# A change to a kernel

A Trainium2 kernel in raw Bass. Each change is traced through the code before it is run; then its result is given, and at the end why.

## The inputs

From the reference program:

~~~python
kernel_name = 'mk_seq_postln_d1_jaxref_r8_7190a7'
_drawn_inputs = setup_inputs
def setup_inputs(seed: int=0):
    np.random.seed(seed)
    _w = jnp.asarray
    def _L0_attn_setup():
        import jax, jax.numpy as jnp
        import numpy as np
        B, T, C, H = (2, 256, 128, 16)
        R = 32
        LORA_SCALE = 0.5
        HD = C // H
        def lora_linear(x, w, b, la, lb):
            return x @ w.T + b + LORA_SCALE * (x @ la.T @ lb.T)
        key = jax.random.key(seed)
        ks = jax.random.split(key, 8)
        std = 0.02
        return {'x': jax.random.normal(ks[0], (B, T, C), jnp.float32), 'w_attn': jax.random.normal(ks[1], (3 * C, C), jnp.float32) * std, 'b_attn': jnp.zeros((3 * C,), jnp.float32), 'la_attn': jax.random.normal(ks[2], (R, C), jnp.float32) * std, 'lb_attn': jax.random.normal(ks[3], (3 * C, R), jnp.float32) * std, 'w_proj': jax.random.normal(ks[4], (C, C), jnp.float32) * std, 'b_proj': jnp.zeros((C,), jnp.float32), 'la_proj': jax.random.normal(ks[5], (R, C), jnp.float32) * std, 'lb_proj': jax.random.normal(ks[6], (C, R), jnp.float32) * std}
    _L0_attn_in = _L0_attn_setup()
    def _L0_ffn_setup():
        import jax, jax.numpy as jnp
        import numpy as np
        NUM_EXPERTS = 8
        TOP_K = 2
        B, T, D, F = (4, 256, 128, 352)
        key = jax.random.key(seed)
        ks = jax.random.split(key, 5)
        return {'x': jax.random.normal(ks[0], (B, T, D), dtype=jnp.float32), 'router_w': jax.random.normal(ks[1], (D, NUM_EXPERTS), dtype=jnp.float32) * 0.02, 'gate_proj': jax.random.normal(ks[2], (NUM_EXPERTS, D, F), dtype=jnp.float32) * 0.02, 'up_proj': jax.random.normal(ks[3], (NUM_EXPERTS, D, F), dtype=jnp.float32) * 0.02, 'down_proj': jax.random.normal(ks[4], (NUM_EXPERTS, F, D), dtype=jnp.float32) * 0.02}
    _L0_ffn_in = _L0_ffn_setup()
    _d = {'L0_attn_x': _L0_attn_in['x'], 'L0_attn_w_attn': _L0_attn_in['w_attn'], 'L0_attn_b_attn': _L0_attn_in['b_attn'], 'L0_attn_la_attn': _L0_attn_in['la_attn'], 'L0_attn_lb_attn': _L0_attn_in['lb_attn'], 'L0_attn_w_proj': _L0_attn_in['w_proj'], 'L0_attn_b_proj': _L0_attn_in['b_proj'], 'L0_attn_la_proj': _L0_attn_in['la_proj'], 'L0_attn_lb_proj': _L0_attn_in['lb_proj'], 'L0_ffn_router_w': _L0_ffn_in['router_w'], 'L0_ffn_gate_proj': _L0_ffn_in['gate_proj'], 'L0_ffn_up_proj': _L0_ffn_in['up_proj'], 'L0_ffn_down_proj': _L0_ffn_in['down_proj']}
    _x0 = _d['L0_attn_x']
    _d['L0_attn_x'] = jax.random.normal(jax.random.fold_in(jax.random.key(seed), 1), (4, 512, 128), dtype=_x0.dtype)
    del _x0
    return _d
def setup_inputs(seed=0):
    import zlib
    import numpy as np
    out = dict(_drawn_inputs(seed))
    spreads = {'L0_attn_b_attn': (0.0, 0.398), 'L0_attn_b_proj': (0.0, 0.1)}
    factors = {'L0_attn_w_attn': 8.0,
     'L0_attn_la_attn': 8.0,
     'L0_attn_lb_attn': 8.0,
     'L0_attn_la_proj': 8.0,
     'L0_attn_lb_proj': 8.0,
     'L0_ffn_router_w': 8.0,
     'L0_ffn_gate_proj': 8.0,
     'L0_ffn_up_proj': 8.0,
     'L0_ffn_down_proj': 8.0}
    for name, (base, spread) in spreads.items():
        noise = np.random.default_rng([zlib.crc32(name.encode()), seed]).standard_normal(out[name].shape)
        drawn = base * np.exp(spread * noise) if base else spread * noise
        out[name] = jnp.asarray(drawn.astype(out[name].dtype))
    for name, factor in factors.items():
        out[name] = (out[name] * factor).astype(out[name].dtype)
    return out
~~~

## The kernel

This version passes the check below. Parts that the changes do not touch are left out, as marked.

~~~python
from contextlib import ExitStack
import math
import concourse.bass as bass
from concourse import mybir
ALU = mybir.AluOpType
ACT = mybir.ActivationFunctionType
F32 = mybir.dt.float32
BF16 = mybir.dt.bfloat16
I32 = mybir.dt.int32
U32 = mybir.dt.uint32
AX_X = mybir.AxisListType.X
P = 128
# ... lines 13 to 18 left out
):
    B, T, C = x.shape
# ... lines 21 to 24 left out
    SCALE = float(D) ** -0.5
    EPS = 1e-5
    NEG = -3.0e38
    E = router_w.shape[1]
    F = gate_proj.shape[2]
    TOKENS = B * T
    NT = TOKENS // P
    TB = T // P
    HQ = 4
# ... lines 34 to 39 left out
    HALF = P // 2
# ... lines 41 to 43 left out
    REGION = TOKENS + 2 * P
    MAX_TILES = TOKENS // P
    ET = (2 * TOKENS + E * (P - 1)) // P
    def sure_tiles(batches):
        return -(-(2 * batches * T - E * (P - 1)) // P)
# ... lines 49 to 59 stand in the diff
    chosen = chosen_scratch.rearrange("(j b p t) c -> j b p t c", j=2, b=B, p=P)
    with ExitStack() as ctx:
        def sb(name, shape, dt=F32):
            return ctx.enter_context(nc.sbuf_tensor(name, shape, dt))
        def pb(name, shape, dt=F32):
            return ctx.enter_context(nc.psum_tensor(name, shape, dt))
        def sem(name):
            return ctx.enter_context(nc.semaphore(name))
        X = sb("X", [P, NT, C])
# ... lines 69 to 82 left out
        before = sb("before", [P, P], BF16)
# ... lines 84 to 97 left out
        EARLY = 8 * T
        early = sb("early", [P, EARLY])
# ... lines 100 to 102 left out
        def reuse(*shape):
            n = 1
            for extent in shape:
                n *= extent
            flat = early[:, early_taken[0]:early_taken[0] + n]
            early_taken[0] += n
            assert early_taken[0] <= EARLY
            names = "abcd"[:len(shape)]
            return flat.rearrange(f"p ({' '.join(names)}) -> p {' '.join(names)}",
                                  **{name: extent for name, extent in zip(names[1:], shape[1:])})
# ... lines 113 to 118 left out
        MAX_ROWS = PARTS * (HQ // 2) * HB
# ... lines 120 to 126 left out
        Y = reuse(TB, C)
        yT = reuse(T)
        XR = reuse(TB, C)
        stats = sb("stats", [P, TB, 6])
        mv2 = sb("mv2", [P, B, TB, 2])
        veps2 = sb("veps2", [P, B, TB])
        rstd2 = sb("rstd2", [P, B, TB])
# ... lines 134 to 140 left out
        x1T = reuse(T)
        rows = sb("rows", [P, 2, 2, TB, ROW])
        numbers = sb("numbers", [P, 2, NT], I32)
# ... lines 144 to 158 left out
        over = reuse(E, MAX_TILES)
        counts = sb("counts", [P, PHASES, E])
# ... lines 161 to 167 left out
        euler = sb("euler", [P, TB])
        lower = sb("lower", [P, LISTS, LISTS])
        products = reuse(LISTS, LISTS)
        ends = sb("ends", [P, LISTS])
# ... lines 172 to 177 stand in the diff
        expert_of = sb("expert_of", [P, ET], I32)
        row_of = sb("row_of", [P, ET], I32)
        fill_f = sb("fill_f", [P, E])
        fill_row = sb("fill_row", [P, E], I32)
        region_f = sb("region_f", [P, E])
        fill = sb("fill", [P, 2, ROW])
# ... lines 184 to 188 left out
        early_parts, late_parts = parts_in(early[:, 0:2 * PARTS * T]), parts_in(down_flat[:, 0:2 * PARTS * T])
# ... lines 190 to 203 left out
        xg, ys = old_stacks(Qs, ET, ROW), old_stacks(Ks, ET, C)
        back_halves = [stack[:, QPB * (B - 1):G].rearrange("p g c t -> p (g c t)").bitcast(F32)
                       .rearrange("p (b j t c) -> p b j t c", b=B // 2, j=2, t=TB) for stack in (Qs, Ks)]
        def back(b, j, t0=0, t1=TB):
            return back_halves[b % 2][:, b // 2, j, t0:t1]
# ... lines 209 to 214 stand in the diff
        x_loaded = [sem(f"x_loaded{b}") for b in range(B)]
        consts_ready, ident_ready, ident0, mask_ready = sem("consts_ready"), sem("ident_ready"), sem("ident0"), sem("mask_ready")
        ones_ready, masks_loaded = sem("ones_ready"), sem("masks_loaded")
# ... lines 218 to 237 left out
        xb_ready, lists_ready = sem("xb_ready"), sem("lists_ready")
        fT_full, fT_out, proj_full = sem("fT_full"), sem("fT_out"), sem("proj_full")
        dchain = sem("dchain")
        stats_ready, veps_ready, rstd_ready = sem("stats_ready"), sem("veps_ready"), sem("rstd_ready")
# ... lines 242 to 248 left out
        tables_ready = [sem(f"tables_ready{p}") for p in range(PHASES)]
        counted = sem("counted")
        experts_loaded = sem("experts_loaded")
        xg_loaded = [sem(f"xg_loaded{i}") for i in range(RING)]
        xgT_full, xgT_ready = sem("xgT_full"), sem("xgT_ready")
        gate_full, gu_full, silu_done, h_ready = sem("gate_full"), sem("gu_full"), sem("silu_done"), sem("h_ready")
        weights_ready, y_full, ys_ready = sem("weights_ready"), sem("y_full"), sem("ys_ready")
# ... lines 256 to 262 stand in the diff
        NU = len(S_UNITS)
        MASKED_FROM = G - 2
        def q_slot(g, u):
# ... lines 266 to 268 left out
        def s_view(n, i, at):
            return slot[n][:, :].rearrange("p (c k) -> p c k", c=2)[:, :, at:at + (i + 1) * HALF]
        def t_view(u, n):
            kb, _, heads = T_UNITS[u]
            return slot[n][:, :].rearrange("p (a c k) -> p a c k", a=2, k=[512, 512, 256, 128][kb])[:, :, 0:heads // 2, 0:PW[kb]]
        def p_view(par, kb):
            return Pt[:, par, POFF[kb]:POFF[kb] + HQ * PW[kb]].rearrange("p (h q) -> p h q", h=HQ)
        def number_column(b, j):
            return rows[:, b % 2, j, :, C:C + 1].rearrange("p t a -> p (t a)").bitcast(I32)
# ... lines 278 to 299 left out
        def free_rows(a):
            return slice(HALF * a + PRODUCTS, HALF * a + PRODUCTS + BLOCK * PARTS, BLOCK)
        def clear_stacks(eng, b):
            for stack in (Qs, Ks):
                last = eng.memset(stack[:, QPB * b:QPB * (b + 1)].rearrange("p g c t -> p (g c t)").bitcast(I32), 0)
            last.then_inc(cleared[b], 1)
        FIRST_RESULTS = 6
        def expert_steps(step):
            for s in range(ET + 1):
# ... lines 309 to 311 left out
        def _(sp):
            sp.dma_start(X[:, 0:TB, :], x_tiles[:, 0:TB, :]).then_inc(x_loaded[0], 16)
# ... lines 314 to 316 left out
            for b in range(1, B):
                sp.dma_start(X[:, b * TB:(b + 1) * TB, :], x_tiles[:, b * TB:(b + 1) * TB, :]).then_inc(x_loaded[b], 16)
# ... lines 319 to 365 left out
            for g in range(6, G):
                store_maxrows(g)
                if g == 6 + E // 2:
# ... lines 369 to 374 stand in the diff
                ring = j % RING
                at = first_row(j)
                if j >= RING:
                    sp.wait_ge(xg_loaded[ring], 16 * (j // RING))
                sp.dma_start(xg[:, j, :], rows_scratch[bass.ds(at, P), :]).then_inc(xg_loaded[ring], 16)
# ... lines 380 to 383 left out
            for j in range(TILES_FROM[1]):
# ... lines 385 to 387 left out
            for j in range(TILES_FROM[1], TILES_FROM[2] - E // 2):
                load_rows(j)
            sp.wait_ge(fills_ready, 1)
            for e in range(E):
                if e % 2 == 0:
                    load_rows(TILES_FROM[2] - E // 2 + e // 2)
                at = sp.value_load(fill_row[0:1, e:e + 1], min_val=e * REGION, max_val=e * REGION + TOKENS)
                sp.dma_start(rows_scratch[bass.ds(at, 2 * P), :].rearrange("(p a) c -> p (a c)", a=2),
                             fill[:, :, :].rearrange("p a c -> p (a c)")).then_inc(filled, 16)
# ... lines 397 to 399 left out
            for j in range(TILES_FROM[2], ET):
                load_rows(j)
            for j in range(OLD_TILES - RING, OLD_TILES):
                sp.wait_ge(y_scattered[j % RING], 16 * (j // RING + 1))
            for b in range(B - 1):
# ... lines 405 to 420 stand in the diff
            pool.dma_start(RW[:, :], router_w).then_inc(rw_loaded, 16)
            pool.memset(identf[:, :], 0.0).then_inc(ident0, 1)
            pool.memset(pick[:, :], 0.0).then_inc(ident0, 1)
            pool.memset(tri[:, :], 0.0).then_inc(ident0, 1)
            pool.wait_ge(ident0, 3)
            pool.affine_select(out=identf[:, :], in_=identf[:, :], compare_op=ALU.not_equal, fill=1.0,
                               base=0, pattern=[[-1, P]], channel_multiplier=1).then_inc(ident_ready, 1)
            middle = pick[:, HALF:2 * HALF]
            pool.affine_select(out=middle, in_=middle, compare_op=ALU.not_equal, fill=1.0,
                               base=0, pattern=[[-1, HALF]], channel_multiplier=1).then_inc(ident0, 1)
            pool.wait_ge(ident0, 4)
            pool.affine_select(out=middle, in_=middle, compare_op=ALU.not_equal, fill=1.0,
                               base=-HALF, pattern=[[-1, HALF]], channel_multiplier=1).then_inc(consts_ready, 1)
            upper = tri[0:HALF, :]
            pool.affine_select(out=upper, in_=upper, compare_op=ALU.is_ge, fill=NEG,
                               base=0, pattern=[[-1, P]], channel_multiplier=1).then_inc(mask_ready, 1)
            pool.wait_ge(ident_ready, 1)
            pool.tensor_copy(identb[:, :], identf[:, :]).then_inc(consts_ready, 1)
            for h in range(2):
                other = slice(HALF * (1 - h), HALF * (2 - h))
# ... lines 441 to 445 left out
            pool.affine_select(out=upper, in_=upper, compare_op=ALU.is_ge, fill=NEG,
                               base=-HALF, pattern=[[1, P]], channel_multiplier=-1).then_inc(mask_ready, 1)
            pool.memset(ones_rows[:, :].bitcast(I32), ONE_ONE).then_inc(ones_ready, 1)
# ... lines 449 to 464 left out
            pool.affine_select(out=before[:, :], in_=onesb[:, :], compare_op=ALU.is_gt, fill=0.0,
                               base=0, pattern=[[1, P]], channel_multiplier=-1)
            pool.iota(lanes[:, :, :], pattern=[[0, TB], [1, E]], base=0, channel_multiplier=0,
                      allow_small_or_imprecise_dtypes=True)
            pool.iota(numbers[:, :, :].rearrange("p j (b t) -> p j b t", b=B), pattern=[[TOKENS, 2], [T, B], [1, TB]], base=0,
                      channel_multiplier=TB)
# ... lines 471 to 476 stand in the diff
            pool.memset(lower[:, :, :], 1.0).then_inc(ident0, 1)
            pool.wait_ge(ident0, 7)
            pool.affine_select(out=lower[:, :, :], in_=lower[:, :, :], compare_op=ALU.is_ge, fill=0.0,
                               base=0, pattern=[[1, LISTS], [-1, LISTS]], channel_multiplier=0)
            pool.memset(fill[:, :, :], 0.0).then_inc(ident0, 1)
            pool.wait_ge(ident0, 8)
            pool.memset(fill[:, :, C:C + 1].bitcast(I32), NO_ROW).then_inc(lists_ready, 1)
# ... lines 484 to 487 left out
            def add_bias(b):
                pool.wait_ge(xT_full, b + 1)
                for t in range(b * TB, (b + 1) * TB):
                    last = pool.tensor_tensor(X[:, t, :], X[:, t, :], bp_rows[:, :], ALU.add)
                last.then_inc(xb_ready, 1)
            def value_bias(b):
                pool.wait_ge(values_out, b + 1)
                for t in range(TB):
                    last = pool.tensor_tensor(V9[:, QPB * b:QPB * (b + 1), t, :, 0:D],
                                              values[:, b, t * C:(t + 1) * C].rearrange("p (i h d) -> p i h d", i=QPB, h=HQ),
                                              bv_rows[:, :].rearrange("p (i h d) -> p i h d", i=QPB, h=HQ), ALU.add)
                last.then_inc(v_out, 1)
            def late_rests(n):
                b, s = 2 + n // 2, n % 2
                pool.wait_ge(qk_out, n + 1)
                pool.tensor_tensor(qk[:, b - 2, s, :], qk[:, b - 2, s, :], parts[b][:, s, 0, :], ALU.subtract).then_inc(late_rest, 1)
            def split_max(g):
# ... lines 505 to 512 left out
                pool.tensor_tensor(r, m, p[0], ALU.subtract).then_inc(mchain, 1)
# ... lines 514 to 516 left out
                pool.tensor_tensor(p[2], r, p[1], ALU.subtract).then_inc(mparts_ready, 1)
            def select(g, kb):
                pool.wait_ge(exp_done, NU * g + [2, 4, 5, 6][kb])
                v = p_view(g % 2, kb)[:, :, 0:P]
                pool.affine_select(out=v, in_=v, compare_op=ALU.is_ge, fill=0.0, base=0,
                                   pattern=[[0, HQ], [1, P]], channel_multiplier=-1).then_inc(selected, 1)
            def inverse_deviation(b):
                pool.wait_ge(stats_ready, b + 1)
                pool.tensor_scalar(veps[:, :], mv[:, :, 1], EPS, None, ALU.add).then_inc(veps_ready, 1)
                pool.wait_ge(veps_ready, b + 1)
                pool.tensor_tensor(rstd[:, :], veps[:, :], minus_half[:, :], ALU.pow).then_inc(rstd_ready, 1)
            def number_rows(b):
# ... lines 529 to 534 left out
                pool.tensor_copy(X[:, b * TB:(b + 1) * TB, :], rows[:, b % 2, 0, :, 0:C]).then_inc(numbered, 1)
# ... lines 536 to 543 left out
            def gates(b):
                first, second = (rows[:, b % 2, j, :, C + 1] for j in range(2))
# ... lines 546 to 551 left out
                pool.tensor_scalar(gap[:, :], egap[:, :], 1.0, None, ALU.add).then_inc(gate_chain, 1)
# ... lines 553 to 555 left out
                pool.tensor_tensor(second, first, egap[:, :], ALU.mult).then_inc(gates_done, 1)
# ... lines 557 to 647 left out
            pool.wait_ge(exp_done, NU * G)
            scatter_rows(B - 2, 3)
            for tile in range(4):
                pool.wait_ge(gate_full, tile + 1)
# ... lines 652 to 657 stand in the diff
                pool.indirect_dma_start(chosen_scratch, bass.IndirectOffsetOnAxis(xg[:, j, C:C + 1].bitcast(U32), 0),
                                        ys[:, j, :], None, bounds_check=2 * TOKENS - 1,
                                        oob_is_err=False).then_inc(y_scattered[ring], 16)
            inverse_deviation(B - 1)
# ... lines 662 to 669 left out
            scatter_rows(B - 1, 1)
            at = FIRST_RESULTS + 2
            for n, rows_ in ((0, (2,)), (1, (3, 4)), (2, (5,)), (3, (6, 7))):
                pool.wait_ge(ys_ready, at + n)
# ... lines 674 to 693 stand in the diff
        @block.scalar
        def _(act):
            act.dma_start(LB[:, 3, :], lb_proj).then_inc(lb_loaded, 16)
            for s in range(2):
# ... lines 698 to 727 left out
            copy_high(0, 0, slot[0][:, 0:T])
            copy_high(0, 1, slot[0][:, T:2 * T])
            copy_high(1, 0, slot[2][:, 0:T])
            copy_high(1, 1, slot[2][:, T:2 * T])
            copy_values(0, slot[1][:, T:2 * T])
            copy_values(1, slot[1][:, 0:T])
# ... lines 734 to 816 left out
            def silu(s):
# ... lines 818 to 821 left out
                act.activation(sg[:, two, :], slot[two][:, 0:NFC * P], ACT.Silu).then_inc(silu_done, 1)
            def weigh(j):
                act.wait_ge(y_full, j + 1)
                act.activation(ys[:, j, :], pvo[:, 0:C], ACT.Copy, scale=xg[:, j, C + 1:C + 2]).then_inc(ys_ready, 1)
            def expert_step(s):
                if s == 6:
                    copy_scores(B - 1)
                if s < ET:
# ... lines 830 to 835 left out
                    copy_x1(B - 1)
                if s >= 1:
                    weigh(s - 1)
# ... lines 839 to 856 stand in the diff
            def link(instruction):
                instruction.then_inc(dchain, 1)
                chain[0] += 1
                dve.wait_ge(dchain, chain[0])
# ... lines 861 to 864 left out
            dve.tensor_scalar(lbT[:, :, :].rearrange("r j p -> r (j p)"), slot[1][0:LORA_R, 0:T], LORA_SCALE, None,
                              ALU.mult).then_inc(weights_out, 1)
            dve.wait_ge(weights_full, 2)
            for j in range(2):
                for _, _, n0, n1 in PIECES:
                    last = dve.tensor_copy(WTf[:, j, n0:n1].rearrange("p (a d g) -> p a d g", a=2, d=D),
                                           slot[2][:, j * C + n0:j * C + n1].rearrange("p (g a d) -> p a d g", a=2, d=D))
            last.then_inc(first_weights, 1)
            for j in range(2):
                dve.tensor_copy(WT[:, j, :].rearrange("p (a d g) -> p a d g", a=2, d=D),
                                slot[2][:, j * C:(j + 1) * C].rearrange("p (g a d) -> p a d g", a=2, d=D))
            dve.tensor_copy(WT[:, 2, :], slot[2][:, 2 * C:3 * C]).then_inc(weights_out, 1)
            def split(b, s, out):
                high, mid, low = (parts[b][:, s, e, :] for e in range(PARTS))
                dve.wait_ge(high_out[s], b + 1)
                dve.scalar_tensor_tensor(out=out, in0=slot[2 * b][:, s * T:(s + 1) * T], scalar=(bqk if b else bqkf)[:, s:s + 1], in1=high,
                                         op0=ALU.add, op1=ALU.subtract).then_inc(split_rest, 1)
# ... lines 882 to 884 left out
                dve.tensor_tensor(low, out, mid, ALU.subtract).then_inc(low_out[s], 1)
# ... lines 886 to 888 left out
            def late_lows(n):
                b, s = 2 + n // 2, n % 2
                dve.wait_ge(late_mid, n + 1)
                dve.tensor_tensor(parts[b][:, s, 2, :], qk[:, b - 2, s, :], parts[b][:, s, 1, :], ALU.subtract).then_inc(low_out[s], 1)
            def row_max(g, u):
# ... lines 894 to 896 left out
                for i, at in S_UNITS[u]:
                    last = dve.tensor_reduce(negm[:, g % 2, :, i], s_view(q_slot(g, u), i, at), AX_X, ALU.max, negate=True)
                last.then_inc(max_done, 1)
            def normalize(g):
# ... lines 901 to 905 left out
                dve.tensor_tensor(Y[:, :, i * HQ * D:(i + 1) * HQ * D].rearrange("p t (h d) -> p t h d", h=HQ), v[:, :, :, 0:D],
                                  rl[:, :, :].rearrange("p t (h a) -> p t h a", a=1).broadcast_to([P, TB, HQ, D]),
                                  ALU.mult).then_inc(y_done, 1)
            def statistics(src, mean_variance, t0=0, t1=TB):
                for t in range(t0, t1):
                    last = dve.bn_stats(stats[:, t, :], src[:, t, :])
                link(last)
                for t in range(t0, t1):
                    last = dve.bn_aggr(mean_variance[:, t, :], stats[:, t, :])
                last.then_inc(stats_ready, 1)
            def residual(b):
                dve.wait_ge(xb_ready, b + 1)
                dve.wait_ge(proj_full, b + 1)
                dve.tensor_tensor(XR[:, :, :].rearrange("p t c -> p (t c)"), bank(b),
                                  X[:, b * TB:(b + 1) * TB, :].rearrange("p t c -> p (t c)"), ALU.add).then_inc(residual_done, 1)
            def deviations(b):
                dve.wait_ge(residual_done, b + 1)
                statistics(XR, mv)
            def shift_mean(b):
                dve.wait_ge(rstd_ready, b + 1)
                dve.scalar_tensor_tensor(out=shift1[:, :], in0=mv[:, :, 0], scalar=-1.0, in1=rstd[:, :],
                                         op0=ALU.mult, op1=ALU.mult).then_inc(shift1_ready, 1)
            def choose_two(b):
# ... lines 929 to 931 left out
                link(last)
                for t in range(TB):
                    last = dve.max_index(topi[:, t, :], top[:, t, :], sc[:, t, :])
                dve.tensor_tensor(gap[:, :], top[:, :, 1], top[:, :, 0], ALU.subtract).then_inc(gap_ready, 1)
                link(last)
            def mark_chosen(b):
                link(dve.tensor_copy(topf[:, :, :].rearrange("p j t -> p t j"), topi[:, :, 0:2]))
                for j in range(2):
                    last = dve.tensor_tensor(hot[:, j], lanes[:, :, :],
                                             topf[:, j, :].rearrange("p (t a) -> p t a", a=1).broadcast_to([P, TB, E]), ALU.is_equal)
                link(last)
                link(dve.tensor_tensor(hots[:, :, :], hot[:, 0], hot[:, 1], ALU.add))
                with nc.allow_low_precision(reason="counts up to four are exact in bf16"):
                    dve.tensor_reduce(hot_sum[:, :], hots[:, :, :].rearrange("p t e -> p e t"), AX_X, ALU.add).then_inc(hot_ready, 1)
# ... lines 946 to 948 left out
            def rank_rows(b):
# ... lines 950 to 952 left out
                for j in range(2):
                    last = dve.tensor_tensor(ranks[:, j], hot[:, j], bank(b)[:, 0:TB * E].rearrange("p (t e) -> p t e", e=E), ALU.mult)
                last.then_inc(prefix_read, 1)
            def place_rows(b):
                dve.wait_ge(prefix_read, b + 1)
                link(dve.tensor_reduce(rank[:, :, :], ranks[:, :, :, :], AX_X, ALU.add))
                dve.tensor_tensor(carry[:, :], carry[:, :], hot_sum[:, :], ALU.add)
                if b >= 2:
                    dve.wait_ge(scattered[b - 2], 2 * TB * 16)
                dve.scalar_tensor_tensor(out=place[:, b % 2], in0=topf[:, :, :], scalar=float(REGION), in1=rank[:, :, :],
                                         op0=ALU.mult, op1=ALU.add).then_inc(place_ready, 1)
            def whole_tiles(out, p, rounding):
                link(dve.scalar_tensor_tensor(out=over[:, :, :], in0=steps16[:, :, :], scalar=float(rounding),
                                              in1=counts[:, p].rearrange("p (e a) -> p e a", a=1).broadcast_to([P, E, MAX_TILES]),
                                              op0=ALU.add, op1=ALU.is_lt))
                return dve.tensor_reduce(out, over[:, :, :], AX_X, ALU.add)
# ... lines 969 to 985 left out
            def lists_passed(p):
# ... lines 987 to 989 left out
                link(dve.tensor_tensor(past_p, tile_no[:, 0:n, 0:1].broadcast_to([P, n, lists]), over_tiles(ends[:, 0:lists]), ALU.is_ge))
                link(dve.tensor_tensor(pastn_p, past_p, over_tiles(to_next[:, 0:lists]), ALU.mult))
            def tiles_lists(p):
                _, _, past_p, pastn_p, expert_p, first_p, _ = list_of(p)
                dve.tensor_reduce(expert_p, past_p, AX_X, ALU.add)
                link(dve.tensor_reduce(first_p, pastn_p, AX_X, ALU.add))
            def tiles_firsts(p):
                lists, n, past_p, _, expert_p, first_p, behind_p = list_of(p)
                link(dve.scalar_tensor_tensor(out=first_p, in0=tile_no[:, 0:n, 0], scalar=starts[:, 0:1], in1=first_p,
                                              op0=ALU.add, op1=ALU.subtract))
                if lists == LISTS:
                    link(dve.tensor_scalar(behind_p, first_p, -1.0, finish[:, LISTS - 1:LISTS], ALU.mult, ALU.add))
                    link(dve.tensor_tensor(behind_p, behind_p, past_p[:, :, LISTS - 1], ALU.mult))
                    link(dve.tensor_tensor(first_p, first_p, behind_p, ALU.add))
            def tiles_rows(p):
                lists, n, past_p, _, expert_p, first_p, _ = list_of(p)
                first = TILES_FROM[p]
                if lists == LISTS:
                    link(dve.scalar_tensor_tensor(out=expert_p, in0=past_p[:, :, E - 1], scalar=-float(E), in1=expert_p,
                                                  op0=ALU.mult, op1=ALU.add))
                    link(dve.tensor_scalar(expert_p, expert_p, float(E - 1), None, ALU.min))
                link(dve.tensor_scalar(first_p, first_p, float(P), None, ALU.mult))
                dve.tensor_copy(expert_of[:, first:first + n], expert_p)
                dve.scalar_tensor_tensor(out=row_of[:, first:first + n], in0=expert_p, scalar=float(REGION), in1=first_p,
                                         op0=ALU.mult, op1=ALU.add).then_inc(tables_ready[p], 1)
            def lists_stopped(p):
                n = list_of(p)[1]
                link(dve.tensor_tensor(started[:, :], ends[:, 0:E], left[:, 0:E], ALU.subtract))
                link(dve.tensor_scalar(started[:, :], started[:, :], -1.0, float(n), ALU.mult, ALU.add))
                link(dve.scalar_tensor_tensor(out=now[:, :], in0=started[:, :], scalar=0.0, in1=left[:, 0:E], op0=ALU.max, op1=ALU.min))
                link(dve.tensor_tensor(done_tiles, done_tiles, now[:, :], ALU.add))
# ... lines 1021 to 1027 left out
            def old_tiles():
                link(whole_tiles(finish[:, 0:E], PHASES - 2, 0))
                link(dve.tensor_copy(starts[:, E:LISTS], finish[:, 0:E]))
            def fills():
                link(dve.tensor_tensor(fill_f[:, :], counts[:, PHASES - 1], region_f[:, :], ALU.add))
# ... lines 1033 to 1067 left out
            dve.wait_ge(lists_ready, 1)
# ... lines 1069 to 1084 left out
            def copy_weights(j):
                if j == 0:
                    dve.wait_ge(experts_loaded, 16 * 4 * E)
                if j in TILES_FROM:
                    dve.wait_ge(tables_ready[TILES_FROM.index(j)], 1)
# ... lines 1090 to 1093 left out
            def hidden(s):
                two = s % 2
                dve.wait_ge(silu_done, s + 1)
                dve.wait_ge(gu_full, s + 1)
# ... lines 1098 to 1103 stand in the diff
                    copy_weights(s + 1)
                if s == 0:
                    normalize(G - 1)
                if s == 6:
# ... lines 1108 to 1110 left out
                if s == 9:
                    list_lengths(PHASES - 1)
                if s == 10:
                    list_ends(PHASES - 1)
                if s == 11:
                    lists_passed(PHASES - 1)
                if s == 12:
                    tiles_lists(PHASES - 1)
                if s == 13:
# ... lines 1120 to 1125 stand in the diff
                    residual(B - 1)
                    deviations(B - 1)
                if s == 3:
                    shift_mean(B - 1)
                if s == 6:
                    mark_chosen(B - 1)
# ... lines 1132 to 1150 stand in the diff
                                         op0=ALU.mult, op1=ALU.mult).then_inc(shift_ready, 1)
# ... lines 1152 to 1170 stand in the diff
                pe.wait_ge(x_loaded[b], 16)
                if b:
                    pe.wait_ge(xT_out, b)
                for t in range(TB):
                    last = pe.transpose(misc[:, t * P:(t + 1) * P], X[:, b * TB + t, :], identf[:, :])
# ... lines 1176 to 1179 left out
            for j in range(4):
                last = pe.transpose(slot[1][0:LORA_R, j * P:(j + 1) * P], LB[:, j, :], identf[:, :])
            last.then_inc(weights_full, 1)
            pe.wait_ge(w_loaded, 16)
            for j in range(3):
                pe.matmul(slot[2][:, j * C:(j + 1) * C], WA[:, j, :], identf[:, :], start=(j == 0), stop=False, skip_group_check=True)
            pe.wait_ge(la_loaded, 16)
            pe.wait_ge(weights_out, 1)
            pe.matmul(slot[2][:, 0:3 * C], LA[:, 0, :], lbT[:, 0:3, :].rearrange("r j p -> r (j p)"), start=False, stop=True,
                      skip_group_check=True).then_inc(weights_full, 1)
# ... lines 1190 to 1198 left out
            project_qk(0, 0, slot[0][:, 0:T])
            project_qk(0, 1, slot[0][:, T:2 * T])
            pe.wait_ge(weights_out, 2)
            pe.wait_ge(xT_out, 2)
            project_qk(1, 0, slot[2][:, 0:T])
            project_qk(1, 1, slot[2][:, T:2 * T])
            project_values(0, slot[1][:, T:2 * T])
            project_values(1, slot[1][:, 0:T])
            transpose_x(2)
            pe.wait_ge(late_loaded, 16 * LATE_DMAS)
            pe.matmul(pvo[:, 0:C], WP[:, :], identf[:, :], start=True, stop=False, skip_group_check=True)
            pe.matmul(pvo[:, 0:C], LA[:, 1, :], lbT[:, 3, :], start=False, stop=True, skip_group_check=True).then_inc(weights_full, 1)
            def half(tile, a):
# ... lines 1212 to 1216 left out
            def scores_q(g, u):
                for n, (i, at) in enumerate(S_UNITS[u]):
                    v = s_view(q_slot(g, u), i, at)
                    for a, c, h in QUARTERS:
                        pe.matmul(v[HALF * h:HALF * (h + 1), c, i * HALF:(i + 1) * HALF], half(pick, a)[:, HALF:2 * HALF], half(tri, a)[:, 0:HALF],
                                  start=(n == 0), stop=False, skip_group_check=True)
                for i, at in S_UNITS[u]:
                    v = s_view(q_slot(g, u), i, at)
                    for a, c, h in QUARTERS:
                        last = pe.matmul(v[HALF * h:HALF * (h + 1), c, :], half(Qs, a)[:, g, c, i * HALF:(i + 1) * HALF],
                                         half(Ks, a)[:, g, c, 0:(i + 1) * HALF], start=False, stop=True, skip_group_check=True)
                last.then_inc(scores_for_max, 1)
            def scores_k(g, u):
# ... lines 1230 to 1232 left out
                if masked:
                    for a in range(2):
                        dst, picked, mask = mask_piece(v[:, a, :, 0:P], half(pick, a)[:, 0:P], half(tri_after, a))
                        pe.matmul(dst, picked, mask, start=True, stop=False, skip_group_check=True)
                    for a in range(2):
                        dst, picked, mask = mask_piece(v[:, a, :, 0:HALF], half(pick, a)[:, HALF:3 * HALF], half(tri_after, a)[:, HALF:P])
                        pe.matmul(dst, picked, mask, start=False, stop=False, skip_group_check=True)
                for c in range(heads // 2):
                    for a in range(2):
                        row = HALF * a
                        last = pe.matmul(v[:, a, c, :], Ks[row:row + HALF, g, h0 // 2 + c, kb * P:(kb + 1) * P],
                                         Qs[row:row + HALF, g, h0 // 2 + c, kb * P:T], start=not masked, stop=True,
                                         skip_group_check=masked)
                last.then_inc(scores_for_exp, 1)
            def transpose_max(g):
                pe.wait_ge(mparts_ready, g + 1)
                first, second = (mparts[:, g % 2, MAX_ROWS * c:MAX_ROWS * (c + 1)] for c in range(2))
                pe.matmul(misc[0:MAX_ROWS, 0:P], first, identb[:, :], start=True, stop=False, skip_group_check=True)
                pe.matmul(misc[0:MAX_ROWS, 0:P], second, swap[:, :], start=False, stop=True, skip_group_check=True).then_inc(mT_full, 1)
# ... lines 1252 to 1290 left out
            def count_before(b):
# ... lines 1292 to 1300 left out
                pe.matmul(bank(b)[:, TB * E:TB * E + E], onesb[:, :], hot_sum[:, :], start=False, stop=True,
                          skip_group_check=True).then_inc(prefix_full, 1)
# ... lines 1303 to 1463 left out
            for g in range(G - 2):
# ... lines 1465 to 1472 left out
                if g == 4:
                    pe.wait_ge(lists_ready, 1)
# ... lines 1475 to 1477 left out
            def transpose_rows(j):
                ring = j % RING
                pe.wait_ge(xg_loaded[ring], 16 * (j // RING + 1))
                if j >= 1:
                    pe.wait_ge(xgT_ready, j)
                pe.transpose(misc[:, 0:P], xg[:, j, 0:C], identf[:, :]).then_inc(xgT_full, 1)
            def gate_up(s):
# ... lines 1485 to 1489 left out
                for w, full in enumerate((gate_full, gu_full)):
                    for k, (f0, fn) in enumerate(FC):
                        last = pe.matmul(slot[two][0:fn, w * T + k * P:w * T + (k + 1) * P], GU_now[:, two, w, f0:f0 + fn], xgT[:, two, :],
                                         start=True, stop=True)
                    last.then_inc(full, 1)
            def down(j, e):
                pe.wait_ge(h_ready, j + 1)
                if j >= 1:
                    pe.wait_ge(ys_ready, j)
                for k, (f0, fn) in enumerate(FC):
# ... lines 1500 to 1505 stand in the diff
            def expert_step(s):
                if s + 1 == TILES_FROM[1]:
                    pe.wait_ge(tables_ready[1], 1)
                if s == 0:
                    experts[0] = expert_number(0)
                if s + 1 < ET:
                    transpose_rows(s + 1)
                if s < ET:
# ... lines 1514 to 1523 left out
                if s + 1 < ET:
                    if s + 1 == TILES_FROM[2]:
                        pe.wait_ge(tables_ready[2], 1)
# ... lines 1527 to 1532 stand in the diff
                    route(B - 1)
            pe.wait_ge(experts_loaded, 16 * 4 * E)
            weighted_values(G - 1, 1)
            pe.wait_ge(tables_ready[0], 1)
            pe.wait_ge(y_done, G - 1)
            transpose_rows(0)
# ... lines 1539 to 1544 stand in the diff
_OUTS = [((4, 512, 128), 'float32')]
def kernel(**inputs):
    import numpy as _np
    import concourse.bacc as _bacc
# ... lines 1549 to 1565 left out
~~~

## The check

Each version is built for the chip and then run in the instruction-level simulator with its race detector on. The run must end, and the outputs must be finite and agree with the reference within bounds. A version can fail by a data race, a semaphore race, a deadlock, NaN or inf, wrong values, a read of memory that it has not written, or a refusal by the build. The simulator fills memory that was never written with NaN and refuses most reads of bytes that still belong to an earlier tile.

## Change 1, to the kernel above

~~~diff
--- before.py
+++ after.py
@@ -49,11 +49,14 @@
     TILES_FROM = (0, sure_tiles(B - 2), sure_tiles(B - 1), ET)
     PHASES = len(TILES_FROM) - 1
     OLD_TILES = (2 * (B - 1) * T + E * (P - 1)) // P
+    ADDED = 3
+    FIRST_ADDED = ET - ADDED
     LISTS = 2 * E
     ROW = C + 2
     NO_ROW = 1 << 20
     ONE_ONE = 0x3F803F80
     RING = 8
+    assert FIRST_ADDED >= OLD_TILES
     assert (T, C, TB, QPB) == (512, P, 4, 4) and PRODUCTS < BLOCK and PARTS <= D
     x_tiles = x.rearrange("b (t p) c -> p (b t) c", p=P)
     out_tiles = out.rearrange("b (t p) c -> p (b t) c", p=P)
@@ -172,6 +175,10 @@
         tile_no = sb("tile_no", [P, ET, 1])
         past = reuse((ET - TILES_FROM[PHASES - 1]) * LISTS)
         pastn = reuse((ET - TILES_FROM[PHASES - 1]) * LISTS)
+        token_no = reuse(T)
+        targets = early[:, 0:ADDED * T].rearrange("p (n t) -> p n t", n=ADDED)
+        target = sb("target", [P, ADDED])
+        second = sb("second", [P, ADDED])
         expert_f = sb("expert_f", [P, ET])
         first_f = sb("first_f", [P, ET])
         behind = sb("behind", [P, ET])
@@ -209,6 +216,7 @@
         slot = [pb(f"slot{i}", [P, 2 * T]) for i in range(3)]
         pvo = pb("pvo", [P, T])
         misc = pb("misc", [P, T])
+        added_bank = slot[2][:, 0:T]
         def bank(b):
             return misc[:, :] if b < B - 1 else slot[2][:, T:2 * T]
         lb_loaded, w_loaded, la_loaded, late_loaded, bqk_loaded = sem("lb_loaded"), sem("w_loaded"), sem("la_loaded"), sem("late_loaded"), sem("bqk_loaded")
@@ -256,7 +264,8 @@
         y_scattered = [sem(f"y_scattered{i}") for i in range(RING)]
         back_loaded = [sem(f"back_loaded{i}") for i in range(B)]
         shift_ready, norm2, last_half, out_stored = sem("shift_ready"), sem("norm2"), sem("last_half"), sem("out_stored")
-        rows_done, late_back = sem("rows_done"), sem("late_back")
+        results_cleared, targets_ready, added_full = sem("results_cleared"), sem("targets_ready"), sem("added_full")
+        shared_adds = sem("shared_adds")
         gate_chain, gates_done = sem("gate_chain"), sem("gates_done")
         S_UNITS = [((7, 0),), ((6, 0),), ((5, 0),), ((4, 0),), ((3, 0), (2, T // 2)), ((1, 0), (0, T // 2))]
         T_UNITS = [(0, 0, 2), (0, 2, 2), (1, 0, 2), (1, 2, 2), (2, 0, 4), (3, 0, 4)]
@@ -369,6 +378,11 @@
                     sp.wait_ge(stacks_loaded[3], 16 * STACK_DMAS)
                 if g < 6 + E:
                     load_expert(g - 6)
+                if g == 6 + E:
+                    sp.wait_ge(lists_ready, 1)
+                    for j in range(2):
+                        for t in range(0, TB, 2):
+                            sp.dma_start(chosen[j, B - 1, :, t:t + 2], fill[:, :, 0:C]).then_inc(results_cleared, 16)
             def first_row(j):
                 return sp.value_load(row_of[0:1, bass.ds(j, 1)], min_val=0, max_val=E * REGION - P)
             def load_rows(j):
@@ -405,16 +419,16 @@
                 for j in range(2):
                     sp.dma_start(back(b, j), chosen[j, b]).then_inc(back_loaded[b], 16)
             for r in range(RING):
-                sp.wait_ge(y_scattered[r], 16 * len(range(r, ET, RING)))
-            sp.sem_inc(rows_done, 1)
+                sp.wait_ge(y_scattered[r], 16 * len(range(r, FIRST_ADDED, RING)))
             for j in range(2):
-                sp.dma_start(back(B - 1, j, 0, TB // 2), chosen[j, B - 1, :, 0:TB // 2]).then_inc(back_loaded[B - 1], 16)
-            for b in range(B - 1):
+                sp.dma_start(back(B - 1, j), chosen[j, B - 1]).then_inc(back_loaded[B - 1], 16)
+            for b in range(B - 2):
                 sp.wait_ge(norm2, b + 1)
                 sp.dma_start(out_tiles[:, b * TB:(b + 1) * TB, :], X[:, b * TB:(b + 1) * TB, :]).then_inc(out_stored, 16)
-            half = slice((B - 1) * TB, (B - 1) * TB + TB // 2)
-            sp.wait_ge(norm2, B)
-            sp.dma_start(out_tiles[:, half, :], X[:, half, :]).then_inc(out_stored, 16)
+            for n in range(2):
+                half = slice((B - 1) * TB + n * TB // 2, (B - 1) * TB + (n + 1) * TB // 2)
+                sp.wait_ge(last_half, n + 1)
+                sp.dma_start(out_tiles[:, half, :], X[:, half, :]).then_inc(out_stored, 16)
             sp.wait_ge(out_stored, 16 * (B + 1))
         @block.gpsimd
         def _(pool):
@@ -471,6 +485,8 @@
             pool.iota(steps16[:, :, :], pattern=[[0, E], [P, MAX_TILES]], base=0, channel_multiplier=0,
                       allow_small_or_imprecise_dtypes=True)
             pool.iota(tile_no[:, :, :], pattern=[[1, ET], [0, 1]], base=0, channel_multiplier=0,
+                      allow_small_or_imprecise_dtypes=True)
+            pool.iota(token_no[:, :], pattern=[[1, TB], [TB, P]], base=(B - 1) * T, channel_multiplier=0,
                       allow_small_or_imprecise_dtypes=True)
             pool.iota(region_f[:, :], pattern=[[REGION, E]], base=0, channel_multiplier=0,
                       allow_small_or_imprecise_dtypes=True)
@@ -652,6 +668,8 @@
                 scatter_rows(B - 2, 4 + tile)
             def scatter_results(j):
                 ring = j % RING
+                if j == TILES_FROM[PHASES - 1]:
+                    pool.wait_ge(results_cleared, 16 * 2 * (TB // 2))
                 pool.wait_ge(ys_ready, j + 1)
                 if j >= RING:
                     pool.wait_ge(y_scattered[ring], 16 * (j // RING))
@@ -674,20 +692,31 @@
                 for r in rows_:
                     scatter_rows(B - 1, r)
             scattered_results = FIRST_RESULTS
-            for n in range(at + 4, ET + 1):
+            for n in range(at + 4, FIRST_ADDED + 1):
                 pool.wait_ge(ys_ready, n)
                 for _ in range(2 if n % 3 == 0 else 1):
                     if scattered_results < n:
                         scatter_results(scattered_results)
                         scattered_results += 1
-            for j in range(scattered_results, ET):
+            for j in range(scattered_results, FIRST_ADDED):
                 scatter_results(j)
             def last_deviation(n, b, t0, t1):
                 pool.wait_ge(stats_ready, B + n + 1)
                 pool.tensor_scalar(veps2[:, b, t0:t1], mv2[:, b, t0:t1, 1], EPS, None, ALU.add).then_inc(veps_ready, 1)
                 pool.wait_ge(veps_ready, B + n + 1)
                 pool.tensor_tensor(rstd2[:, b, t0:t1], veps2[:, b, t0:t1], minus_half[:, t0:t1], ALU.pow).then_inc(rstd_ready, 1)
-            for b in range(B - 1):
+            def add_result(b, j):
+                if j == 0:
+                    pool.wait_ge(back_loaded[b], 32)
+                else:
+                    pool.wait_ge(shared_adds, 2)
+                tiles = X[:, b * TB:(b + 1) * TB, :]
+                pool.tensor_tensor(tiles, tiles, back(b, j), ALU.add).then_inc(shared_adds, 1)
+            add_result(B - 3, 0)
+            add_result(B - 2, 0)
+            last_deviation(0, 0, 0, TB)
+            add_result(B - 2, 1)
+            for b in range(1, B - 1):
                 last_deviation(b, b, 0, TB)
             last_deviation(B - 1, B - 1, 0, TB // 2)
             last_deviation(B, B - 1, TB // 2, TB)
@@ -839,18 +868,15 @@
             expert_steps(expert_step)
             def normed2(b):
                 act.wait_ge(shift_ready, b + 1)
-                for t in range(TB if b < B - 1 else TB // 2):
+                for t in range(TB):
                     tile = X[:, b * TB + t, :]
                     last = act.activation(tile, tile, ACT.Identity, bias=shift2[:, b, t:t + 1], scale=rstd2[:, b, t:t + 1])
                 last.then_inc(norm2, 1)
-            act.wait_ge(rows_done, 1)
-            for j in range(2):
-                act.dma_start(back(B - 1, j, TB // 2, TB), chosen[j, B - 1, :, TB // 2:TB]).then_inc(late_back, 16)
-            for b in range(B):
+            for b in range(B - 1):
                 normed2(b)
-            half = slice(B * TB - TB // 2, B * TB)
-            act.wait_ge(last_half, 1)
-            act.dma_start(out_tiles[:, half, :], X[:, half, :]).then_inc(out_stored, 16)
+            third = slice((B - 2) * TB, (B - 1) * TB)
+            act.wait_ge(norm2, B - 1)
+            act.dma_start(out_tiles[:, third, :], X[:, third, :]).then_inc(out_stored, 16)
         @block.vector
         def _(dve):
             chain = [0]
@@ -1098,6 +1124,14 @@
                 if s >= 2:
                     dve.wait_ge(y_full, s - 1)
                 dve.tensor_tensor(hid[:, two, :], slot[two][:, T:T + NFC * P], sg[:, two, :], ALU.mult).then_inc(h_ready, 1)
+            def tell_targets():
+                for j in range(FIRST_ADDED, ET):
+                    dve.wait_ge(xg_loaded[j % RING], 16 * (j // RING + 1))
+                link(dve.tensor_copy(target[:, :], xg[:, FIRST_ADDED:ET, C:C + 1].rearrange("p n a -> p (n a)").bitcast(I32)))
+                link(dve.tensor_scalar(second[:, :], target[:, :], float(TOKENS), -float(TOKENS), ALU.is_ge, ALU.mult))
+                link(dve.tensor_tensor(target[:, :], target[:, :], second[:, :], ALU.add))
+            def mark_targets(n):
+                dve.tensor_scalar(targets[:, n, :], token_no[:, :], target[:, n:n + 1], None, ALU.is_equal).then_inc(targets_ready, 1)
             def expert_step(s):
                 if s + 1 < ET:
                     copy_xT(s + 1)
@@ -1120,6 +1154,10 @@
                     tiles_firsts(PHASES - 1)
                 if s == 14:
                     tiles_rows(PHASES - 1)
+                if s == FIRST_ADDED - 3:
+                    tell_targets()
+                if 0 <= s - (FIRST_ADDED - 2) < ADDED:
+                    mark_targets(s - (FIRST_ADDED - 2))
                 if s < ET:
                     hidden(s)
                 if s == 2:
@@ -1132,19 +1170,22 @@
                 if s == 7:
                     rank_rows(B - 1)
                     place_rows(B - 1)
-            def add_results(b, t0, t1):
-                for j in range(2):
-                    tiles = X[:, b * TB + t0:b * TB + t1, :]
-                    link(dve.tensor_tensor(tiles, tiles, back(b, j, t0, t1), ALU.add))
-            def add_old(b):
-                dve.wait_ge(back_loaded[b], 32)
-                add_results(b, 0, TB)
-                statistics(X[:, b * TB:(b + 1) * TB, :], mv2[:, b])
-            def add_last(semaphore, t0, t1):
-                b = B - 1
-                dve.wait_ge(semaphore, 32)
-                add_results(b, t0, t1)
+            def add_result(b, j):
+                tiles = X[:, b * TB:(b + 1) * TB, :]
+                link(dve.tensor_tensor(tiles, tiles, back(b, j), ALU.add))
+            def last_statistics(b, t0=0, t1=TB):
                 statistics(X[:, b * TB:(b + 1) * TB, :], mv2[:, b], t0, t1)
+            def add_last(n, t0, t1):
+                dve.wait_ge(added_full, n + 1)
+                tiles = X[:, (B - 1) * TB + t0:(B - 1) * TB + t1, :].rearrange("p t c -> p (t c)")
+                link(dve.tensor_tensor(tiles, added_bank[:, t0 * C:t1 * C], tiles, ALU.add))
+                last_statistics(B - 1, t0, t1)
+            def normed_half(n, t0, t1):
+                dve.wait_ge(rstd_ready, 2 * B + n)
+                for t in range(t0, t1):
+                    tile = X[:, (B - 1) * TB + t, :]
+                    last = dve.tensor_scalar(tile, tile, mv2[:, B - 1, t, 0:1], rstd2[:, B - 1, t:t + 1], ALU.subtract, ALU.mult)
+                last.then_inc(last_half, 1)
             def shift(b, t1=TB):
                 dve.wait_ge(rstd_ready, B + b + 1)
                 dve.scalar_tensor_tensor(out=shift2[:, b, 0:t1], in0=mv2[:, b, 0:t1, 0], scalar=-1.0, in1=rstd2[:, b, 0:t1],
@@ -1152,19 +1193,26 @@
             copy_weights(0)
             copy_xT(0)
             expert_steps(expert_step)
-            for b in range(B - 1):
-                add_old(b)
-                if b:
-                    shift(b - 1)
-            add_last(back_loaded[B - 1], 0, TB // 2)
-            shift(B - 2)
-            add_last(late_back, TB // 2, TB)
-            shift(B - 1, TB // 2)
-            dve.wait_ge(rstd_ready, 2 * B + 1)
-            for t in range(TB // 2, TB):
-                tile = X[:, (B - 1) * TB + t, :]
-                last = dve.tensor_scalar(tile, tile, mv2[:, B - 1, t, 0:1], rstd2[:, B - 1, t:t + 1], ALU.subtract, ALU.mult)
-            last.then_inc(last_half, 1)
+            dve.wait_ge(back_loaded[0], 32)
+            for j in range(2):
+                add_result(0, j)
+            last_statistics(0)
+            dve.wait_ge(shared_adds, 1)
+            add_result(1, 1)
+            last_statistics(1)
+            dve.wait_ge(shared_adds, 3)
+            dve.wait_ge(stats_ready, B + 2)
+            last_statistics(2)
+            shift(0)
+            dve.wait_ge(back_loaded[B - 1], 32)
+            for j in range(2):
+                add_result(B - 1, j)
+            shift(1)
+            add_last(0, 0, TB // 2)
+            shift(2)
+            add_last(1, TB // 2, TB)
+            normed_half(0, 0, TB // 2)
+            normed_half(1, TB // 2, TB)
         @block.tensor
         def _(pe):
             def transpose_x(b):
@@ -1500,6 +1548,14 @@
                     last = pe.matmul(pvo[:, 0:C], hid[0:fn, j % 2, k * P:(k + 1) * P], DW[0:fn, bass.ds(e, 1), k, :].rearrange("p e c -> p (e c)"),
                                      start=(k == 0), stop=(k == NFC - 1))
                 last.then_inc(y_full, 1)
+            def add_to_tokens(n):
+                pe.wait_ge(targets_ready, n + 1)
+                pe.wait_ge(ys_ready, FIRST_ADDED + n + 1)
+                for t in range(TB):
+                    last = pe.matmul(added_bank[:, t * C:(t + 1) * C], targets[:, n, t * P:(t + 1) * P], ys[:, FIRST_ADDED + n, :],
+                                     start=(n == 0 and t == 0), stop=(n == ADDED - 1), skip_group_check=True)
+                    if n == ADDED - 1 and t % 2 == 1:
+                        last.then_inc(added_full, 1)
             def expert_number(j):
                 return pe.value_load(expert_of[0:1, bass.ds(j, 1)], min_val=0, max_val=E - 1)
             experts = {}
@@ -1527,6 +1583,8 @@
                     experts[s + 1] = expert_number(s + 1)
                 if s >= 1:
                     down(s - 1, experts[s - 1])
+                if s >= FIRST_ADDED + 2:
+                    add_to_tokens(s - FIRST_ADDED - 2)
                 if s == 1:
                     transpose_y(B - 1)
                 if s == 5:
@@ -1539,6 +1597,7 @@
             weighted_values(G - 1, 2)
             weighted_values(G - 1, 3)
             expert_steps(expert_step)
+            add_to_tokens(ADDED - 1)
 _INS = ['L0_attn_x', 'L0_attn_w_attn', 'L0_attn_b_attn', 'L0_attn_la_attn', 'L0_attn_lb_attn', 'L0_attn_w_proj',
         'L0_attn_b_proj', 'L0_attn_la_proj', 'L0_attn_lb_proj', 'L0_ffn_router_w', 'L0_ffn_gate_proj',
         'L0_ffn_up_proj', 'L0_ffn_down_proj']
~~~

### Trace

1. Hunks in order.
   - Constants: `ADDED = 3`, `FIRST_ADDED`, an assert.
   - Buffers: `token_no` (`reuse(T)`), `targets` (`early[:, 0:1536]`), `target`, `second`. `added_bank = slot[2][:, 0:T]`.
   - Semaphores: `results_cleared`, `targets_ready`, `added_full`, `shared_adds`; `rows_done` and `late_back` go.
   - SP: clears `chosen[j, B-1]`, waits for fewer scatters, loads whole `back(B-1, j)`, new stores.
   - Pool: iota of `token_no`, a wait at tile 17, scatters only to `FIRST_ADDED`, `add_result`.
   - ACT: `normed2` for three batches, one store.
   - DVE: `tell_targets`, `mark_targets`, new tail.
   - PE: `add_to_tokens`.

2. Constants. B=4, T=512, E=8, TOKENS=2048. ET = 5112//128 = 39, OLD_TILES = 4088//128 = 31, TILES_FROM = (0, 9, 17, 39), FIRST_ADDED = 36. The assert 36 >= 31 holds. Do tiles 36 to 38 hold only last-batch rows? The old lists fill at most 31 tiles and the new lists come after them, so yes.

3. Target arithmetic. Row numbers are `j*2048 + b*512 + 4p + t`. `token_no[t*128+p] = 1536 + t + 4p`, the same for b=3. `second` is -2048 where target >= 2048, so both choices reduce to the token. NO_ROW becomes 1048576-2048 and matches nothing. The three DVE operations are linked and the `[P,1]` scalar is fp32. The values are right.

4. Clearing. `g == 14` lies in range(6, 16). Four DMAs give 64, and Pool waits `16*2*2` = 64 at j=17, the first tile that can hold last-batch rows. `fill[:, :, 0:C]` is zero once `lists_ready` is 1. Rows left unscattered are therefore zero. Closed.

5. Scatter counts. SP waits `len(range(r, 36, 8))`: 5 for r=0..3, 4 for r=4..7. Pool scatters j=0..35, so the counts agree. `tell_targets` at s=33 waits 16*5 = 80 on rings 4, 5, 6; loads 4, 12, 20, 28, 36 give 80. SP issues all loads before its waits on scatters, so no cycle.

6. PE steps. `add_to_tokens(0)` runs at s=38, (1) at s=39, (2) after the loop. Waits on `ys_ready` are 37, 38, 39. The last needs weigh(38), which needs down(38), issued at s=39 before it. `targets_ready` comes from DVE at s=34, 35, 36. No deadlock. The first matmul has `start` at n=0, t=0 only, which clears the bank's bits; t=1..3 then overwrite disjoint columns and n=1, 2 add. This is the idiom the Trainium skill's PSUM page allows. The product `targets.T @ ys` gives [token, C] in the layout of X.

7. Pool and DVE tail. `shared_adds`: Pool makes 1 (batch 1), 2 (batch 2, j=0), 3 (batch 2, j=1). DVE waits 1 before `add_result(1, 1)`; Pool's wait `back_loaded[b]` >= 32 covers both loads, so that read is ordered. DVE waits 3 before statistics(2). `stats_ready` goes 5, 6, 7, 8, 9; Pool waits 5 before its third add, then 6 to 9. `rstd_ready` is waited at 5, 6, 7, then 8 and 9 in `normed_half`. The `stats` buffer is guarded between batches by linked adds or `wait_ge(stats_ready, B + 2)`. Closed.

8. Stores. SP stores batches 0 and 1, ACT batch 2 after norm2 = 3, SP the two halves after `last_half` 1 and 2. Five DMAs give 80 = 16*(B+1). Closed.

9. `added_full`. For n=2 PE increments at t=1 and at t=3, all in `slot[2][:, 0:T]`, one 2 KiB bank. DVE does `wait_ge(added_full, 1)` and then reads columns 0:256. Is anything ordering that read against the t=2 and t=3 matmuls into the same bank? DVE's preceding waits include `back_loaded[3]` (follows scatters up to tile 35), `rstd_ready` 5 and 6 and `shared_adds` 3; none follows `ys_ready` 39 or the last matmuls. Nothing orders them. The columns differ, but the Trainium skill's PSUM page says a TensorE write and a VectorE read in one bank and quadrant collide even at disjoint columns, and asks for a guard by bank. In time DVE arrives late, after a DMA chain and several 512-wide operations, so overlap is unlikely; only an order-based check at bank level must meet it.

10. `token_no`. Pool writes it in the set-up section, in front of `lists_ready`, while the `reuse` space lies over `early`. Printed reuses before it: Y, yT, XR, x1T (2048), over 128, products 256, past and pastn 22*16*2 = 704, sum 3136. So it starts at 3136 or later, beyond the 3072 floats of `early_parts`. Does it fit? The assert needs it to end by 4096, leaving 448. If that holds, the former reuse total was at most 3584 = 7T, yet EARLY was 8*T. That hints that other early-phase data reaches `early[6T:8T]`. The printed `split(b, s, out)` takes such a scratch. The lines placing it are left out, so this is only a possibility: the other late DVE buffers are written after the early phase, but this iota has no printed wait in front of it.

11. `targets` covers early[0:1536], over Y, yT and part of XR. Their last uses are near steps 0 to 3; DVE writes at s=34. DVE's `y_full` waits order PE's earlier reads. Closed for the printed names. `token_no` at 3136 or above does not overlap it.

12. `added_bank` earlier held scores and weights, consumed long before; `bank(B-1)` is the other half of slot[2], another bank. `second` as a local in `gates` and `transpose_max` does not disturb the outer tensor. Operands on Pool are all in SBUF.

13. Weighing. Counts, values and progress hold. Two unordered places remain: the bank-level pair of `add_last(0)` with PE's last two matmuls, which nothing printed orders on any schedule, and the early iota into reused space, which rests on omitted lines. Both would appear as a data race. The forecast is a race, with real doubt, since the DVE read falls well after the matmuls in time.

Verdict before the run: it fails with a data race (chance of passing: 42 in 100).

### Result

The version failed with a data race.

~~~text
PsumBankConflict: PSUM bank conflict (core 0): DVE READ(slot2) and the earlier PE WRITE(slot2) both use PSUM bank 4, partitions 0-31, and nothing orders them: the earlier instruction is PE instruction #2224 and engine DVE is only synchronized with PE instructions through #2222.
Prior Instruction I-8051 :  PE Matmult out=[dt.float32@slot2_set+384:[[1024, 128], [1, 128]]] in=[dt.float32@Ks_set+4864:[[8192, 128], [1, 128]], dt.float32@early_set+1408:[[4096, 128], [1, 128]]] start_tensor_calc=False stop_tensor_calc=True tile_size=(128, 128) tile_position=(0, 0)  update:S[added_full]++1
Current Instruction I-4007 : DVE TensorTensor wait:S[added_full]>=1 out=[dt.float32@X_set+1536:[[2048, 128], [1, 256]]] in=[dt.float32@slot2_set:[[1024, 128], [1, 256]], dt.float32@X_set+1536:[[2048, 128], [1, 256]]] op=AluOpType.add  update:S[dchain]++1
~~~

## Trying a fix

Step 9 found this fault. The DVE read behind `added_full` >= 1 (I-4007) is ordered only through PE #2222, the t=1 matmul. PE #2224, at `slot2` column 384, is the t=3 matmul, in the same bank 4. The read needs the second increment.

~~~diff
--- before.py
+++ after.py
@@ -1177,5 +1177,5 @@
                 statistics(X[:, b * TB:(b + 1) * TB, :], mv2[:, b], t0, t1)
             def add_last(n, t0, t1):
-                dve.wait_ge(added_full, n + 1)
+                dve.wait_ge(added_full, 2)
                 tiles = X[:, (B - 1) * TB + t0:(B - 1) * TB + t1, :].rearrange("p t c -> p (t c)")
                 link(dve.tensor_tensor(tiles, added_bank[:, t0 * C:t1 * C], tiles, ALU.add))
~~~

Both halves now wait for the increment of the t=3 matmul, the last write to the bank, so no PE write is left unordered. PE increments `added_full` exactly twice and waits for nothing from this DVE tail, so no cycle arises. The remaining risk is a fault hidden behind the first: a later access in the tail, wrong values, or the `token_no` space of step 10, although the run already went past that early iota. Chance of passing: 87 in 100.

The patched version passed the check.

The run confirms that waiting for the second `added_full` increment removes the conflict and that step 10's doubt showed no fault. It is a cure in the simulator, not run on a chip. Given up: the first half's add and statistics may no longer overlap the t=2 and t=3 matmuls. The t=1 increment now releases nothing alone; a single one after t=3, with a wait for 1, would give the same order.

## Why change 1 failed

PSUM must be guarded by bank and quadrant, not by column: the Trainium skill's PSUM page says that overlapping accesses by two engines raise `PSUM_COLLISION` and mostly return wrong data. Before the change these lines needed no such guard, because the tail's adds read only `X` and `back`, both in SBUF. A chip would be harmed whenever the read and the last matmuls overlap; whether they do in time is not run.

The trace in hindsight. Step 9 decided it, naming the read, the t=2 and t=3 matmuls and the missing wait. Its "overlap is unlikely" is a timing guess, not run.

Step 10 says "this iota has no printed wait in front of it". False: `pool.wait_ge(ident0, 3)`, `pool.wait_ge(ident0, 4)` and `pool.wait_ge(ident_ready, 1)` precede it, though none concerns `early`. Its suspicion rests on left-out lines. The patched version leaves `token_no` untouched and passed, so the check found no fault there.

Step 11's "part of XR" is wrong: Y comes first and Y, yT and XR total 1536, so `targets` covers all of XR.

To carry over. When a change lets an engine read part of a PSUM bank after an intermediate semaphore count, check that every later matmul behind that count that writes the same bank and quadrant, even in other columns, is ordered before or after the read.
